# A change to a kernel

A Trainium2 kernel in Tile for eight cores. Each change is traced through the code before it is run; then its result is given, and at the end why.

## The inputs

From the reference program:

~~~python
kernel_name = 'mk_decoder_preln_d1_seqx_r4_de9f5f'
~~~

The reference program's inputs, by name, type and shape, before any split over the cores:

~~~text
x: bfloat16 [16, 128, 256]
ctx_512: bfloat16 [16, 128, 128]
L0_attn_Wq: bfloat16 [8, 16, 256, 64]
L0_attn_bq: bfloat16 [8, 16, 64]
L0_attn_Wk: bfloat16 [8, 16, 256, 64]
L0_attn_bk: bfloat16 [8, 16, 64]
L0_attn_Wv: bfloat16 [8, 16, 256, 64]
L0_attn_bv: bfloat16 [8, 16, 64]
L0_attn_Wo: bfloat16 [8, 1024, 256]
L0_attn_bo: bfloat16 [8, 256]
L0_attn_ln1_s: bfloat16 [8, 256]
L0_attn_ln1_b: bfloat16 [8, 256]
L0_attn_W1: bfloat16 [8, 256, 1024]
L0_attn_b1: bfloat16 [8, 1024]
L0_attn_W2: bfloat16 [8, 1024, 256]
L0_attn_b2: bfloat16 [8, 256]
L0_attn_ln2_s: bfloat16 [8, 256]
L0_attn_ln2_b: bfloat16 [8, 256]
L0_xattn_Wq: bfloat16 [256, 256]
L0_xattn_bq: bfloat16 [256]
L0_xattn_Wk: bfloat16 [128, 256]
L0_xattn_bk: bfloat16 [256]
L0_xattn_Wv: bfloat16 [128, 256]
L0_xattn_bv: bfloat16 [256]
L0_xattn_Wo: bfloat16 [256, 256]
L0_xattn_bo: bfloat16 [256]
L0_ffn_gate_w: bfloat16 [8, 256]
L0_ffn_shared_gate: bfloat16 [512, 256]
L0_ffn_shared_up: bfloat16 [512, 256]
L0_ffn_shared_down: bfloat16 [256, 512]
L0_ffn_r_gate: bfloat16 [8, 512, 256]
L0_ffn_r_up: bfloat16 [8, 512, 256]
L0_ffn_r_down: bfloat16 [8, 256, 512]
~~~

## The kernel

This version passes the check below. Parts that the changes do not touch are left out, as marked.

~~~python
from contextlib import ExitStack
import concourse.bass as bass
import concourse.tile as tile
from concourse import mybir
from concourse.masks import make_identity
from concourse.kernels.custom_comms.mesh import tile_mesh_allgather_device
A = mybir.AluOpType
AF = mybir.ActivationFunctionType
F32 = mybir.dt.float32
BF = mybir.dt.bfloat16
X = mybir.AxisListType.X
NL = 8
# ... lines 13 to 19 left out
def kernel(tc, ins, outs):
    nc = tc.nc
    ins = {k: v[:] for k, v in ins.items()}
    outs = [o[:] for o in outs]
    with (
        nc.allow_low_precision(reason="bf16 matmul operands"),
        tc.tile_pool(name="const", bufs=1) as cp,
        tc.tile_pool(name="wts", bufs=2) as wp,
        tc.tile_pool(name="act", bufs=2) as ap,
        tc.tile_pool(name="moe", bufs=1) as mp,
# ... lines 30 to 33 left out
def body(tc, nc, ins, outs, cp, wp, ap, mp, es):
    V, S, G, T, D = nc.vector, nc.scalar, nc.gpsimd, nc.tensor, nc.sync
    P = {}
    def pools(k):
        if k:
            es.pop_all().close()
        if k:
            P["acc"] = es.enter_context(tc.tile_pool(name="ps3", bufs=1, space=bass.MemoryType.PSUM))
        P["ps"] = es.enter_context(tc.tile_pool(name=f"ps{k}", bufs=5 if k else 6, space=bass.MemoryType.PSUM))
        P["ps2"] = es.enter_context(tc.tile_pool(name=f"psb{k}", bufs=2, space=bass.MemoryType.PSUM))
    pools(0)
    def big():
        return P["ps"].tile([128, 512], F32, name="big")
    def small(shape, dt=F32):
        return P["ps2"].tile(shape, dt, name="sm")
    def bigx(shape, dt=F32):
        return P["ps"].tile(shape, dt, name="big")
# ... lines 51 to 65 left out
    def load_w(l, w, part):
# ... lines 67 to 74 left out
        else:
            t = wp.tile([128, 2, 1024], BF, name="W1")
            D.dma_start(t[:], ins["L0_attn_W1"][l].rearrange("(t p) n -> p t n", p=128))
            w["W1"] = t
# ... lines 79 to 131 left out
    def tp(xh):
        pt = small([128, 2, 128], BF)
# ... lines 134 to 164 left out
    def pcols():
        pcol_ps = small([128, 128], BF)
# ... lines 167 to 193 left out
    x1, x2, X_ = {}, {}, {0: {}, 1: {}}
# ... lines 195 to 206 left out
    def pfK(c, b, l, w):
# ... lines 208 to 210 left out
    def pfQ(c, b, l, w):
        c["q"] = prefF(16 + l, brow)
    @op
    def pfW(c, b, l, w):
# ... lines 215 to 250 left out
    def sa(c, b, l, w):
        c["s"] = small([128, 16])
# ... lines 253 to 259 left out
    def sk(c, b, l, w):
        c["sk"] = ap.tile([128, 8], F32, name="sk")
        V.tensor_scalar_max(c["sk"][:], c["s"][:, 0:8], 1e-30)
    @op
    def lng(c, b, l, w):
        c["lng"] = ap.tile([128, 8], F32, name="lng")
        S.activation(c["lng"][:], c["sk"][:], AF.Ln, scale=1e6)
    @op
    def LG(c, b, l, w):
        S.preload_act_table_set(GELU)
    @op
    def LE(c, b, l, w):
# ... lines 272 to 282 left out
    def z2(c, b, l, w, j):
        c["z2", j] = ap.tile([128, 4, 128], F32, name="z2")
        G.tensor_tensor(c["z2", j][:], c["zs", j][:].rearrange("p (a t) -> p a t", a=4),
                        c["lng"][:, 4 * j:4 * j + 4].unsqueeze(2).broadcast_to([128, 4, 128]), A.add)
# ... lines 287 to 295 left out
    def rk(c, b, l, w):
        c["rk"] = ap.tile([128, 8], F32, name="rk")
        V.reciprocal(c["rk"][:], c["sk"][:])
    @op
    def c1(c, b, l, w):
        c["c1"] = ap.tile([128, 8], F32, name="c1")
        V.scalar_tensor_tensor(c["c1"][:], c["s"][:, 8:16], 0.5, c["rk"][:], A.mult, A.mult)
    @op
    def ch(c, b, l, w):
        c["ch"] = ap.tile([128, 8], F32, name="ch")
        V.tensor_add(c["ch"][:], c["c1"][:], bvh[:, l * 8:(l + 1) * 8])
    @op
    def cb(c, b, l, w):
        c["chb"] = ap.tile([128, 3], BF, name="chb")
        V.tensor_add(c["chb"][:], c["c1"][:, 5:8], bvh[:, l * 8 + 5:l * 8 + 8])
    @opj(range(8))
    def at(c, b, l, w, f):
# ... lines 313 to 315 left out
        if f < 4:
            G.tensor_scalar(o, i, 1.0, c["ch"][:, f:f + 1], A.add, A.mult)
        elif f == 4:
            V.scalar_tensor_tensor(o, i, 1.0, c["ch"][:, 4:5].broadcast_to([128, 128]), A.add, A.mult)
        else:
            S.activation(o, i, AF.Copy, scale=c["ch"][:, f:f + 1])
    @op
    def yob(c, b, l, w):
        c["yo"] = small([128, 256])
        c["nw"] = 0
        mm(c["yo"][:], sel(32 + l), brow2[:, 0:256], start=True, stop=False)
    @op
    def yo(c, b, l, w):
        for f in range(5, 8):
            mm(c["yo"][:], c["chb"][:, f - 5:f - 4].broadcast_to([128, 128]), w["Wo"][:, f, :], start=False, stop=False)
        c["nw"] += 1
    @opj(range(8))
    def w(c, b, l, w, f):
        c["nw"] += 1
        mm(c["yo"][:], c["att"][:, f, :], w["Wo"][:, f, :], start=False, stop=(c["nw"] == 9))
    @op
    def gx(c, b, l, w):
        c["gx"] = ap.tile([128, 256], F32, name="g", bufs=3)
        S.activation(c["gx"][:], c["yo"][:], AF.Gelu_apprx_tanh)
# ... lines 340 to 372 left out
    O["ex"] = lambda c, b, l, w: c.update(x2T=evac(c["pt"]))
    def ey(c, b, l, w):
        xT[b] = evac(c["pt"])
    O["ey"] = ey
    @opj((0, 1))
    def W_(c, b, l, w, j):
        mainF(c["hp"][j], w["W1"], c["x2T"], j)
    for j_ in (0, 1):
        O[f"W{j_}"] = O[f"W_{j_}"]
    def gh(j, i):
        def f(c, b, l, w):
            if "h" not in c:
                c["h"] = ap.tile([128, 8, 128], BF, name="hT")
            S.activation(c["h"][:, j * 4 + 2 * i:j * 4 + 2 * i + 2, :],
                         c["hp"][j][:].rearrange("p (a t) -> p a t", a=4)[:, 2 * i:2 * i + 2, :], AF.Gelu_apprx_tanh)
        return f
    def yh(j, i):
        def f(c, b, l, w):
            for q in (4 * j + 2 * i, 4 * j + 2 * i + 1):
                c["ny"] += 1
                mm(c["y"][:], c["h"][:, q, :], w["W2"][:, q, :], start=False, stop=(c["ny"] == 8))
        return f
    @op
    def yb(c, b, l, w):
        c["y"] = small([128, 256])
        c["ny"] = 0
        mm(c["y"][:], sel(40 + l), brow2[:, 0:256], start=True, stop=False)
    for j_ in range(2):
        for i_ in range(2):
            O[f"g{j_}{'ab'[i_]}"] = gh(j_, i_)
            O[f"y{j_}{'ab'[i_]}"] = yh(j_, i_)
    @op
    def gy(c, b, l, w):
        c["gy"] = ap.tile([128, 256], F32, name="g", bufs=3)
        S.activation(c["gy"][:], c["y"][:], AF.Gelu_apprx_tanh)
    @op
    def x1_(c, b, l, w):
        x1[b] = ap.tile([128, 256], F32, name="x1")
        V.scalar_tensor_tensor(x1[b][:], c["lt"][:], c["rs"][:], x0b[b][:], A.mult, A.add)
    def bs(c, b, l, w):
        bn(c, x1[b][:], 1e-5)
        ag(c)
    def ps(c, b, l, w):
        pw(c)
        X_[b]["st"] = (c["mv"], c["rs"])
    O["x1"], O["bs"], O["ps"] = O["x1"] if "x1" in O else x1_, bs, ps
    extras = {}
    def run_extra(n, slot):
        for f in extras.get((n, slot), ()):
            f()
    kblk, vaug, XW = {}, {}, {}
    pc2 = cp.tile([128, 128], F32, name="pc2")
    identf = cp.tile([128, 128], F32, name="identf")
    prio = cp.tile([128, 8], F32, name="prio")
    nms = [cp.tile([128, 128], BF, name=f"nm{b}") for b in range(2)]
    scps = [cp.tile([128, 128], BF, name=f"scp{b}") for b in range(2)]
    hmask = cp.tile([128, 8], F32, name="hmask")
    rows2 = cp.tile([128, 128], BF, name="rows2")
    x0b = {}
    def xdma():
        G.memset(rows2[:], 0.0)
        for i, n in enumerate(("bq", "bk", "bv")):
            D.dma_start(rows2[2 * i:2 * i + 2, :], ins["L0_xattn_" + n].rearrange("(r c) -> r c", c=128))
        for kt in range(2):
            D.dma_start(rows2[8 + 8 * kt:16 + 8 * kt, :], ins["L0_ffn_gate_w"][:, kt * 128:(kt + 1) * 128])
        for nm_, shp, src in (("ctx", [128, 2, 128], ins["ctx_512"].rearrange("b p d -> p b d")),
                              ("xwk", [128, 256], ins["L0_xattn_Wk"]),
                              ("xwv", [128, 256], ins["L0_xattn_Wv"]),
                              ("xwq", [128, 2, 256], ins["L0_xattn_Wq"].rearrange("(t p) n -> p t n", p=128)),
                              ("xwo", [128, 2, 256], ins["L0_xattn_Wo"].rearrange("(t p) n -> p t n", p=128))):
            t = cp.tile(shp, BF, name=nm_)
            D.dma_start(t[:], src)
            XW[nm_] = t
    def xmisc():
        hm1 = cp.tile([128, 8], F32, name="hm1")
        G.memset(hm1[:], 1.0)
        G.affine_select(out=hm1[:], in_=hm1[:], pattern=[[-16, 8]], compare_op=A.is_ge, fill=0.0, base=0, channel_multiplier=1)
        G.affine_select(out=hmask[:], in_=hm1[:], pattern=[[16, 8]], compare_op=A.is_ge, fill=0.0, base=15, channel_multiplier=-1)
        G.tensor_copy(identf[:], ident[:])
        for e in range(8):
            G.memset(prio[:, e:e + 1], float(8 - e))
# ... lines 454 to 471 stand in the diff
        kb = cp.tile([128, 8, 128], BF, name=f"kblk{b}{t}")
        G.tensor_mul(kb[:], kT[:].unsqueeze(1).broadcast_to([128, 8, 128]), hmask[:].unsqueeze(2).broadcast_to([128, 8, 128]))
        kblk[b, t] = kb
# ... lines 475 to 481 stand in the diff
    def mkx0b(b):
        t = ap.tile([128, 256], F32, name="x0b")
        G.tensor_add(t[:], W[NL - 1]["lnb"][:, 3, :], x0[:, b, :])
        x0b[b] = t
    EW = []
    def loadT(t, src, colsn):
        return [lambda kt=kt: D.dma_start_transpose(t[:, kt, :], src[:, kt * 128:(kt + 1) * 128]) for kt in range(colsn // 128)]
    hold = {}
    def expert_w(e):
        p = ("L0_ffn_shared_gate", "L0_ffn_shared_up", "L0_ffn_shared_down") if e == 0 else ("L0_ffn_r_gate", "L0_ffn_r_up", "L0_ffn_r_down")
        sg, su, sd = (ins[n] if e == 0 else ins[n][e - 1] for n in p)
        if e < 5:
            gu = mp.tile([128, 4, 512], BF, name=f"gu{e}")
            wd = mp.tile([128, 4, 256], BF, name=f"dd{e}")[:]
        else:
            gu = wp.tile([128, 4, 512], BF, name=("Wk", "Wq", "Wv", "Wo")[e - 5])
            if e % 2:
                hold["d"] = wp.tile([128, 8, 256], BF, name="W1" if e == 5 else "W2")
            wd = hold["d"][:, 0:4, :] if e % 2 else hold["d"][:, 4:8, :]
        wg, wu = gu[:, 0:2, :], gu[:, 2:4, :]
        EW.append((wg, wu, wd))
        return loadT(wg, sg, 256) + loadT(wu, su, 256) + loadT(wd, sd, 512)
    tq = []
    def early(k):
        def go():
            for _ in range(k):
                if not tq and len(EW) < 5:
                    tq.extend(expert_w(len(EW)))
                if tq:
                    tq.pop(0)()
        return go
    def late():
        for e in range(len(EW), 9):
            tq.extend(expert_w(e))
        while tq:
            tq.pop(0)()
    ex = extras
    ex[0, "dma"] = [xdma]
    for n in range(2, 14):
        ex[n, "dma"] = [early(4)]
    ex[14, "dma"] = [late]
    ex[2, "end"] = [xmisc]
    ex[3, "end"] = [lambda: xctx(0), lambda: xk(0, 0)]
    ex[4, "end"] = [lambda: xctx(1), lambda: xk(0, 1)]
    ex[5, "end"] = [lambda: xk(1, 0), lambda: xv(0)]
# ... lines 527 to 601 stand in the diff
            for k in range(3):
                load_w(n // 2 + 1, W[n // 2 + 1], k)
        run_extra(n, "dma")
    begin(0)
    for name in order:
        o, n = name.split(":")
        n = int(n)
        if name == "sa:0":
            pcols()
        O[o](C[n], n % 2, n // 2, W[n // 2])
        if o == "zx":
            run_extra(n, "end")
            if n + 1 < 2 * NL:
                begin(n + 1)
    pools(1)
    accs = P["acc"].tile([128, 2, 256], F32, name="acc")
    def warm(n):
        for _ in range(n):
            mm(accs[:].rearrange("p a d -> p (a d)"), ident[:], brow2[:, 0:512], start=True, stop=True)
    K = {}
    XS = {"A": X_[0], "B": X_[1]}
    def stats_v(z, eps):
        st = sts[eps].pop(0)
        sts[eps].append(st)
        V.bn_stats(st[:, 0:6], z)
        mv = ap.tile([128, 2], F32, name="mv", bufs=6)
        V.bn_aggr(mv[:], st[:])
        return mv
    def stats_p(mv):
        rs = ap.tile([128, 1], F32, name="rs", bufs=6)
        G.tensor_tensor(rs[:], mv[:, 1:2], mhalf[:], A.pow)
        return rs
    def sb(name, shape, dt=F32, **kw):
        return ap.tile(shape, dt, name=name, **kw)
    s, lw = XS["B"], W[NL - 1]
    lb = lw["lnb"]
    def bz():
        s["z"] = stt[1]["z"]
        s["mv"] = stats_v(s["z"][:], 1e-6)
    def bp():
        s["rs"] = stats_p(s["mv"])
    def bl():
        s["lt"] = ln_a(s["z"][:], s["mv"], 0, lb)
    def bx():
        s["xh"] = ln_b(s["lt"], s["rs"], 0, lb)
    def bt():
        s["pt"] = tp(s["xh"])
    def be():
        xT[1] = evac(s["pt"])
    def br():
        res[1] = resid(s["lt"], s["rs"], 0, lb)
    def bh():
        s["hp"] = prefF(24 + NL - 1, brow2)
    def bm(j):
        mainF(s["hp"][j], lw["W1"], xT[1], j)
    def bg(j):
        if j == 0:
            s["h"] = sb("hT", [128, 8, 128], BF)
        S.activation(s["h"][:, j * 4:(j + 1) * 4, :], s["hp"][j][:].rearrange("p (a t) -> p a t", a=4), AF.Gelu_apprx_tanh)
    def by(j):
        if j == 0:
            s["y2"] = small([128, 256])
            mm(s["y2"][:], sel(40 + NL - 1), brow2[:, 0:256], start=True, stop=False)
        for f in range(4 * j, 4 * j + 4):
            mm(s["y2"][:], s["h"][:, f, :], lw["W2"][:, f, :], start=False, stop=(f == 7))
    def gy():
        s["gy"] = sb("g", [128, 256], bufs=3)
        S.activation(s["gy"][:], s["y2"][:], AF.Gelu_apprx_tanh)
    def bz2():
        z = sb("z", [128, 256], bufs=4)
        V.tensor_add(z[:], s["gy"][:], res[1][:])
        s["z"] = z
    def bs2():
        s["mv"] = stats_v(s["z"][:], 1e-6)
    def bl2():
        s["lt"] = ln_a(s["z"][:], s["mv"], 2, lb)
    def bx1():
        t = sb("x1", [128, 256])
        V.scalar_tensor_tensor(t[:], s["lt"][:], s["rs"][:], x0b[1][:], A.mult, A.add)
        x1[1] = t
    def bst():
        s["mv"] = stats_v(x1[1][:], 1e-5)
    def bps():
        s["st"] = (s["mv"], stats_p(s["mv"]))
    K.update(bz=bz, bp=bp, bl=bl, bx=bx, bt=bt, be=be, br=br, bh=bh, bm0=lambda: bm(0), bm1=lambda: bm(1),
             bg0=lambda: bg(0), bg1=lambda: bg(1), by0=lambda: by(0), by1=lambda: by(1), gy=gy, bz2=bz2, bs2=bs2,
# ... lines 688 to 695 left out
    def batch(p, b):
# ... lines 697 to 703 left out
        def _():
            s["xh"] = xhat(x1[b][:], *s["st"])
# ... lines 706 to 712 left out
        def _():
            s["qp"] = small([128, 2, 128])
# ... lines 715 to 738 left out
        def _():
            s["np"] = small([128, 128], BF)
# ... lines 741 to 752 left out
        def ex(g):
            s["pT", g] = sb("pT", [128, 512], BF, bufs=4)
            S.activation(s["pT", g][:], s["s2", g][:], AF.Exp, scale=0.25)
        def av(g):
            if g == 0:
                s["av"] = small([128, 16, 17])
            for h in range(4):
                mm(s["av"][:, g * 4 + h, :], s["pT", g][:, h * 128:(h + 1) * 128], vaug[b][:, g * 4 + h, :], start=True, stop=True)
        for g in range(4):
            K[f"{p}s2{g}"] = lambda g=g: s2(g)
            K[f"{p}ex{g}"] = lambda g=g: ex(g)
# ... lines 764 to 773 left out
        def _():
            s["op"] = small([128, 2, 128], BF)
# ... lines 776 to 785 left out
        def _():
            s["yx"] = small([128, 256])
# ... lines 788 to 791 left out
        def _():
            x2[b] = sb("x2", [128, 256])
            V.tensor_add(x2[b][:], s["yx"][:], x1[b][:])
# ... lines 795 to 797 left out
        @put("p2")
# ... lines 799 to 805 left out
        def _():
            s["pf"] = small([128, 2, 128])
# ... lines 808 to 818 left out
        def _():
            s["lg"] = small([128, 8])
# ... lines 821 to 842 left out
        def _():
            s["sp"] = small([128, 128], BF)
            T.transpose(s["sp"][:], scps[b][:], ident[:])
        @put("sT")
        def _():
            s["scT"] = sb("scT", [128, 128], BF)
            V.tensor_copy(s["scT"][:], s["sp"][:])
            s["xes"] = [wp.tile([128, 4, 2, 128], BF, name=("W1", "W2")[b] if q else ("Wq", "Wk")[b]) for q in range(2)]
# ... lines 851 to 905 left out
    order = (
        "bz Axh bh w4 bl Atp w1 Aev Aq Aqa bp br bx bt be Asc10 "
        "bm0 bg0 Aqv Asc00 Amx10 Asc11 bm1 bg1 Amx11 Asc01 Amx00 by0 by1 gy EL Amx01 "
        "Ang Anp w1 Anm As21 Aex1 As20 As23 As22 Aex0 Aav0 Aav1 bz2 bs2 bp2 bl2 "
        "bx1 bst bps Aex3 Aav3 w1 Aex2 Aav2 w3 Ars Ao Aop Bxh Aoa Btp Aov "
        "Ay Bev Ax2 Ab2 Bq w1 Bqa Bsc10 w1 Bqv Bsc00 Bsc01 Bmx10 Ap2 Axn Bmx00 "
        "Apf Axf Axb Bmx01 Bsc11 w1 Bmx11 Alg Am Au0 Bng Ae2 Bnp w1 Bnm Bs21 "
# ... lines 913 to 927 left out
~~~

## The check

Each version is built for the chip and then run in the instruction-level simulator with its race detector on. The run must end, and the outputs must be finite and agree with the reference within bounds. A version can fail by a data race, a semaphore race, a deadlock, NaN or inf, wrong values, a read of memory that it has not written, or a refusal by the build. The simulator fills memory that was never written with NaN and refuses most reads of bytes that still belong to an earlier tile. Tile gives a tile its slot at its first write; tiles of one tag take their slots in the order in which the code first writes them, while other ready work may be reordered; a deadlock over slots is found when the kernel is built.

## Change 1, to the kernel above

~~~diff
--- before.py
+++ after.py
@@ -454,18 +454,18 @@
         for b in range(2):
             G.memset(nms[b][:], 0.0)
             G.memset(scps[b][:], 0.0)
-        p2 = bigx([128, 128], BF)
+        p2 = small([128, 128], BF)
         T.transpose(p2[:], rows2[:], ident[:])
         V.tensor_copy(pc2[:], p2[:])
     cTs = {}
     def xctx(b):
-        cps = bigx([128, 128], BF)
+        cps = small([128, 128], BF)
         T.transpose(cps[:], XW["ctx"][:, b, :], ident[:])
         cT = ap.tile([128, 128], BF, name="cT")
         V.tensor_copy(cT[:], cps[:])
         cTs[b] = cT
     def xk(b, t):
-        kp = bigx([128, 128])
+        kp = small([128, 128])
         mm(kp[:], XW["xwk"][:, t * 128:(t + 1) * 128], cTs[b][:], start=True, stop=True)
         kT = ap.tile([128, 128], F32, name="kT")
         V.tensor_scalar_add(kT[:], kp[:], pc2[:, 2 + t:3 + t])
@@ -475,7 +475,7 @@
     def xv(b):
         va = cp.tile([128, 16, 17], BF, name=f"vaug{b}")
         G.memset(va[:], 1.0)
-        vp = bigx([128, 256])
+        vp = small([128, 256])
         mm(vp[:], cTs[b][:], XW["xwv"][:], start=True, stop=True)
         V.tensor_copy(va[:, :, 0:16], vp[:].rearrange("p (h d) -> p h d", h=16))
         vaug[b] = va
@@ -527,75 +527,75 @@
     ex[6, "end"] = [lambda: xk(1, 1), lambda: xv(1)]
     ex[14, "end"] = [lambda: mkx0b(0), lambda: mkx0b(1)]
     order = (
-        "pfK:0 pfQ:0 K0:0 e0:0 K1:0 ph0:0 e1:0 ph1:0 Q0:0 Q1:0 a0:0 a1:0 lq0:0 V0:0 lq1:0 sa:0 sb:0 pp0:0 sk:0 zs0:0 "
-        "V1:0 lng:0 LG:0 sp0:0 zs1:0 z20:0 pp1:0 z21:0 rk:0 th0:0 sp1:0 pfK:1 c1:0 ch:0 cb:0 yob:0 at0:0 yo:0 th1:0 at1:0 "
-        "at2:0 at5:0 at4:0 w1:0 w0:0 at3:0 at6:0 w2:0 w5:0 at7:0 w3:0 w6:0 w4:0 w7:0 pfQ:1 gx:0 K0:1 LE:1 zx:0 bx:0 "
-        "K1:1 agx:0 Q0:1 lx:0 px:0 e0:1 Q1:1 hx:0 qx:0 e1:1 V0:1 ph0:1 a0:1 tx:0 ph1:1 a1:1 sa:1 pp0:1 lq0:1 sb:1 "
-        "pfW:0 lq1:1 sk:1 ex:0 V1:1 zs0:1 lng:1 LG:1 sp0:1 W0:0 zs1:1 z20:1 W1:0 pp1:1 yb:0 rx:0 rk:1 g0a:0 sp1:1 g0b:0 "
-        "y0a:0 c1:1 g1a:0 z21:1 ch:1 y0b:0 cb:1 g1b:0 y1a:0 th0:1 y1b:0 pfK:2 gy:0 at0:1 th1:1 yob:1 zy:0 at1:1 yo:1 at2:1 "
-        "by:0 at5:1 w1:1 w0:1 at3:1 at6:1 w2:1 agy:0 at4:1 w5:1 at7:1 py:0 ly:0 w3:1 w6:1 w4:1 w7:1 hy:0 qy:0 gx:1 "
-        "ty:0 LE:2 zx:1 pfQ:2 ey:0 bx:1 K0:2 agx:1 lx:1 px:1 K1:2 e0:2 Q0:2 hx:1 qx:1 e1:2 ph0:2 Q1:2 a0:2 ry:0 "
-        "ph1:2 V0:2 a1:2 tx:1 lq0:2 sa:2 pp0:2 sb:2 pfW:1 lq1:2 sk:2 V1:2 ex:1 zs0:2 lng:2 LG:2 sp0:2 W0:1 zs1:2 z20:2 "
-        "W1:1 pp1:2 yb:1 g0a:1 rx:1 rk:2 sp1:2 g0b:1 y0a:1 g1a:1 c1:2 z21:2 y0b:1 ch:2 g1b:1 cb:2 y1a:1 th0:2 y1b:1 pfK:3 "
-        "gy:1 at0:2 th1:2 yob:2 zy:1 at1:2 yo:2 at2:2 by:1 at5:2 w1:2 w0:2 at3:2 at6:2 w2:2 agy:1 at4:2 w5:2 at7:2 py:1 "
-        "ly:1 w3:2 w6:2 w4:2 w7:2 hy:1 qy:1 gx:2 ty:1 LE:3 zx:2 pfQ:3 ey:1 bx:2 K0:3 agx:2 lx:2 px:2 K1:3 e0:3 "
-        "Q0:3 hx:2 qx:2 e1:3 ph0:3 Q1:3 a0:3 ry:1 ph1:3 V0:3 a1:3 tx:2 lq0:3 sa:3 pp0:3 sb:3 pfW:2 lq1:3 sk:3 V1:3 "
-        "ex:2 zs0:3 lng:3 LG:3 sp0:3 W0:2 zs1:3 z20:3 W1:2 pp1:3 yb:2 g0a:2 rx:2 rk:3 sp1:3 g0b:2 y0a:2 g1a:2 c1:3 z21:3 "
-        "y0b:2 ch:3 g1b:2 cb:3 y1a:2 th0:3 y1b:2 pfK:4 gy:2 at0:3 th1:3 yob:3 zy:2 at1:3 yo:3 at2:3 by:2 at5:3 w1:3 w0:3 "
-        "at3:3 at6:3 w2:3 agy:2 at4:3 w5:3 at7:3 py:2 ly:2 w3:3 w6:3 w4:3 w7:3 hy:2 qy:2 gx:3 ty:2 LE:4 zx:3 pfQ:4 "
-        "ey:2 bx:3 K0:4 agx:3 lx:3 px:3 K1:4 e0:4 Q0:4 hx:3 qx:3 e1:4 ph0:4 Q1:4 a0:4 ry:2 ph1:4 V0:4 a1:4 tx:3 "
-        "lq0:4 sa:4 pp0:4 sb:4 pfW:3 lq1:4 sk:4 V1:4 ex:3 zs0:4 lng:4 LG:4 sp0:4 W0:3 zs1:4 z20:4 W1:3 pp1:4 yb:3 g0a:3 "
-        "rx:3 rk:4 sp1:4 g0b:3 y0a:3 g1a:3 c1:4 z21:4 y0b:3 ch:4 g1b:3 cb:4 y1a:3 th0:4 y1b:3 pfK:5 gy:3 at0:4 th1:4 yob:4 "
-        "zy:3 at1:4 yo:4 at2:4 by:3 at5:4 w1:4 w0:4 at3:4 at6:4 w2:4 agy:3 at4:4 w5:4 at7:4 py:3 ly:3 w3:4 w6:4 w4:4 "
-        "w7:4 hy:3 qy:3 gx:4 ty:3 LE:5 zx:4 pfQ:5 ey:3 bx:4 K0:5 agx:4 lx:4 px:4 K1:5 e0:5 Q0:5 hx:4 qx:4 e1:5 "
-        "ph0:5 Q1:5 a0:5 ry:3 ph1:5 V0:5 a1:5 tx:4 lq0:5 sa:5 pp0:5 sb:5 pfW:4 lq1:5 sk:5 V1:5 ex:4 zs0:5 lng:5 LG:5 "
-        "sp0:5 W0:4 zs1:5 z20:5 W1:4 pp1:5 yb:4 g0a:4 rx:4 rk:5 sp1:5 g0b:4 y0a:4 g1a:4 c1:5 z21:5 y0b:4 ch:5 g1b:4 cb:5 "
-        "y1a:4 th0:5 y1b:4 pfK:6 gy:4 at0:5 th1:5 yob:5 zy:4 at1:5 yo:5 at2:5 by:4 at5:5 w1:5 w0:5 at3:5 at6:5 w2:5 agy:4 "
-        "at4:5 w5:5 at7:5 py:4 ly:4 w3:5 w6:5 w4:5 w7:5 hy:4 qy:4 gx:5 ty:4 LE:6 zx:5 pfQ:6 ey:4 bx:5 K0:6 agx:5 "
-        "lx:5 px:5 K1:6 e0:6 Q0:6 hx:5 qx:5 e1:6 ph0:6 Q1:6 a0:6 ry:4 ph1:6 V0:6 a1:6 tx:5 lq0:6 sa:6 pp0:6 sb:6 "
-        "pfW:5 lq1:6 sk:6 V1:6 ex:5 zs0:6 lng:6 LG:6 sp0:6 W0:5 zs1:6 z20:6 W1:5 pp1:6 yb:5 g0a:5 rx:5 rk:6 sp1:6 g0b:5 "
-        "y0a:5 g1a:5 c1:6 z21:6 y0b:5 ch:6 g1b:5 cb:6 y1a:5 th0:6 y1b:5 pfK:7 gy:5 at0:6 th1:6 yob:6 zy:5 at1:6 yo:6 at2:6 "
-        "by:5 at5:6 w1:6 w0:6 at3:6 at6:6 w2:6 agy:5 at4:6 w5:6 at7:6 py:5 ly:5 w3:6 w6:6 w4:6 w7:6 hy:5 qy:5 gx:6 "
-        "ty:5 LE:7 zx:6 pfQ:7 ey:5 bx:6 K0:7 agx:6 lx:6 px:6 K1:7 e0:7 Q0:7 hx:6 qx:6 e1:7 ph0:7 Q1:7 a0:7 ry:5 "
-        "ph1:7 V0:7 a1:7 tx:6 lq0:7 sa:7 pp0:7 sb:7 pfW:6 lq1:7 sk:7 V1:7 ex:6 zs0:7 lng:7 LG:7 sp0:7 W0:6 zs1:7 z20:7 "
-        "W1:6 pp1:7 yb:6 g0a:6 rx:6 rk:7 sp1:7 g0b:6 y0a:6 g1a:6 c1:7 z21:7 y0b:6 ch:7 g1b:6 cb:7 y1a:6 th0:7 y1b:6 pfK:8 "
-        "gy:6 at0:7 th1:7 yob:7 zy:6 at1:7 yo:7 at2:7 by:6 at5:7 w1:7 w0:7 at3:7 at6:7 w2:7 agy:6 at4:7 w5:7 at7:7 py:6 "
-        "ly:6 w3:7 w6:7 w4:7 w7:7 hy:6 qy:6 gx:7 ty:6 LE:8 zx:7 pfQ:8 ey:6 bx:7 K0:8 agx:7 lx:7 px:7 K1:8 e0:8 "
-        "Q0:8 hx:7 qx:7 e1:8 ph0:8 Q1:8 a0:8 ry:6 ph1:8 V0:8 a1:8 tx:7 lq0:8 sa:8 pp0:8 sb:8 pfW:7 lq1:8 sk:8 V1:8 "
-        "ex:7 zs0:8 lng:8 LG:8 sp0:8 W0:7 zs1:8 z20:8 W1:7 pp1:8 yb:7 g0a:7 rx:7 rk:8 sp1:8 g0b:7 y0a:7 g1a:7 c1:8 z21:8 "
-        "y0b:7 ch:8 g1b:7 cb:8 y1a:7 th0:8 y1b:7 pfK:9 gy:7 at0:8 th1:8 yob:8 zy:7 at1:8 yo:8 at2:8 by:7 at5:8 w1:8 w0:8 "
-        "at3:8 at6:8 w2:8 agy:7 at4:8 w5:8 at7:8 py:7 ly:7 w3:8 w6:8 w4:8 w7:8 hy:7 qy:7 gx:8 ty:7 LE:9 zx:8 pfQ:9 "
-        "ey:7 bx:8 K0:9 agx:8 lx:8 px:8 K1:9 e0:9 Q0:9 hx:8 qx:8 e1:9 ph0:9 Q1:9 a0:9 ry:7 ph1:9 V0:9 a1:9 tx:8 "
-        "lq0:9 sa:9 pp0:9 sb:9 pfW:8 lq1:9 sk:9 V1:9 ex:8 zs0:9 lng:9 LG:9 sp0:9 W0:8 zs1:9 z20:9 W1:8 pp1:9 yb:8 g0a:8 "
-        "rx:8 rk:9 sp1:9 g0b:8 y0a:8 g1a:8 c1:9 z21:9 y0b:8 ch:9 g1b:8 cb:9 y1a:8 th0:9 y1b:8 pfK:10 gy:8 at0:9 th1:9 yob:9 "
-        "zy:8 at1:9 yo:9 at2:9 by:8 at5:9 w1:9 w0:9 at3:9 at6:9 w2:9 agy:8 at4:9 w5:9 at7:9 py:8 ly:8 w3:9 w6:9 w4:9 "
-        "w7:9 hy:8 qy:8 gx:9 ty:8 LE:10 zx:9 pfQ:10 ey:8 bx:9 K0:10 agx:9 lx:9 px:9 K1:10 e0:10 Q0:10 hx:9 qx:9 e1:10 "
-        "ph0:10 Q1:10 a0:10 ry:8 ph1:10 V0:10 a1:10 tx:9 lq0:10 sa:10 pp0:10 sb:10 pfW:9 lq1:10 sk:10 V1:10 ex:9 zs0:10 lng:10 LG:10 "
-        "sp0:10 W0:9 zs1:10 z20:10 W1:9 pp1:10 yb:9 g0a:9 rx:9 rk:10 sp1:10 g0b:9 y0a:9 g1a:9 c1:10 z21:10 y0b:9 ch:10 g1b:9 cb:10 "
-        "y1a:9 th0:10 y1b:9 pfK:11 gy:9 at0:10 th1:10 yob:10 zy:9 at1:10 yo:10 at2:10 by:9 at5:10 w1:10 w0:10 at3:10 at6:10 w2:10 agy:9 "
-        "at4:10 w5:10 at7:10 py:9 ly:9 w3:10 w6:10 w4:10 w7:10 hy:9 qy:9 gx:10 ty:9 LE:11 zx:10 pfQ:11 ey:9 bx:10 K0:11 agx:10 "
-        "lx:10 px:10 K1:11 e0:11 Q0:11 hx:10 qx:10 e1:11 ph0:11 Q1:11 a0:11 ry:9 ph1:11 V0:11 a1:11 tx:10 lq0:11 sa:11 pp0:11 sb:11 "
-        "pfW:10 lq1:11 sk:11 V1:11 ex:10 zs0:11 lng:11 LG:11 sp0:11 W0:10 zs1:11 z20:11 W1:10 pp1:11 yb:10 g0a:10 rx:10 rk:11 sp1:11 g0b:10 "
-        "y0a:10 g1a:10 c1:11 z21:11 y0b:10 ch:11 g1b:10 cb:11 y1a:10 th0:11 y1b:10 pfK:12 gy:10 at0:11 th1:11 yob:11 zy:10 at1:11 yo:11 at2:11 "
-        "by:10 at5:11 w1:11 w0:11 at3:11 at6:11 w2:11 agy:10 at4:11 w5:11 at7:11 py:10 ly:10 w3:11 w6:11 w4:11 w7:11 hy:10 qy:10 gx:11 "
-        "ty:10 LE:12 zx:11 pfQ:12 ey:10 bx:11 K0:12 agx:11 lx:11 px:11 K1:12 e0:12 Q0:12 hx:11 qx:11 e1:12 ph0:12 Q1:12 a0:12 ry:10 "
-        "ph1:12 V0:12 a1:12 tx:11 lq0:12 sa:12 pp0:12 sb:12 pfW:11 lq1:12 sk:12 V1:12 ex:11 zs0:12 lng:12 LG:12 sp0:12 W0:11 zs1:12 z20:12 "
-        "W1:11 pp1:12 yb:11 g0a:11 rx:11 rk:12 sp1:12 g0b:11 y0a:11 g1a:11 c1:12 z21:12 y0b:11 ch:12 g1b:11 cb:12 y1a:11 th0:12 y1b:11 pfK:13 "
-        "gy:11 at0:12 th1:12 yob:12 zy:11 at1:12 yo:12 at2:12 by:11 at5:12 w1:12 w0:12 at3:12 at6:12 w2:12 agy:11 at4:12 w5:12 at7:12 py:11 "
-        "ly:11 w3:12 w6:12 w4:12 w7:12 hy:11 qy:11 gx:12 ty:11 LE:13 zx:12 pfQ:13 ey:11 bx:12 K0:13 agx:12 lx:12 px:12 K1:13 e0:13 "
-        "Q0:13 hx:12 qx:12 e1:13 ph0:13 Q1:13 a0:13 ry:11 ph1:13 V0:13 a1:13 tx:12 lq0:13 sa:13 pp0:13 sb:13 pfW:12 lq1:13 sk:13 V1:13 "
-        "ex:12 zs0:13 lng:13 LG:13 sp0:13 W0:12 zs1:13 z20:13 W1:12 pp1:13 yb:12 g0a:12 rx:12 rk:13 sp1:13 g0b:12 y0a:12 g1a:12 c1:13 z21:13 "
-        "y0b:12 ch:13 g1b:12 cb:13 y1a:12 th0:13 y1b:12 pfK:14 gy:12 at0:13 th1:13 yob:13 zy:12 at1:13 yo:13 at2:13 by:12 at5:13 w1:13 w0:13 "
-        "at3:13 at6:13 w2:13 agy:12 at4:13 w5:13 at7:13 py:12 ly:12 w3:13 w6:13 w4:13 w7:13 hy:12 qy:12 gx:13 ty:12 LE:14 zx:13 pfQ:14 "
-        "ey:12 bx:13 K0:14 agx:13 lx:13 px:13 K1:14 e0:14 Q0:14 hx:13 qx:13 e1:14 ph0:14 Q1:14 a0:14 ry:12 ph1:14 V0:14 a1:14 tx:13 "
-        "lq0:14 sa:14 pp0:14 sb:14 pfW:13 lq1:14 sk:14 V1:14 ex:13 zs0:14 lng:14 LG:14 sp0:14 W0:13 zs1:14 z20:14 W1:13 pp1:14 yb:13 g0a:13 "
-        "rx:13 rk:14 sp1:14 g0b:13 y0a:13 g1a:13 c1:14 z21:14 y0b:13 ch:14 g1b:13 cb:14 y1a:13 th0:14 y1b:13 pfK:15 gy:13 at0:14 th1:14 yob:14 "
-        "zy:13 at1:14 yo:14 at2:14 by:13 at5:14 w1:14 w0:14 at3:14 at6:14 w2:14 agy:13 at4:14 w5:14 at7:14 py:13 ly:13 w3:14 w6:14 w4:14 "
-        "w7:14 hy:13 qy:13 gx:14 ty:13 LE:15 zx:14 pfQ:15 ey:13 bx:14 K0:15 agx:14 lx:14 px:14 K1:15 e0:15 Q0:15 hx:14 qx:14 e1:15 "
-        "ph0:15 Q1:15 a0:15 ry:13 ph1:15 V0:15 a1:15 tx:14 lq0:15 sa:15 pp0:15 sb:15 pfW:14 lq1:15 sk:15 V1:15 ex:14 zs0:15 lng:15 LG:15 "
-        "sp0:15 W0:14 zs1:15 z20:15 W1:14 pp1:15 yb:14 g0a:14 rx:14 rk:15 sp1:15 g0b:14 y0a:14 g1a:14 c1:15 z21:15 y0b:14 ch:15 g1b:14 cb:15 "
-        "y1a:14 th0:15 y1b:14 yob:15 yo:15 gy:14 at0:15 th1:15 zy:14 at1:15 at2:15 by:14 at5:15 w1:15 w0:15 at3:15 at6:15 w2:15 agy:14 at4:15 "
-        "w5:15 at7:15 py:14 ly:14 w3:15 w6:15 w4:15 w7:15 x1:14 gx:15 bs:14 zx:15 ps:14 "
+        "pfK:0 pfQ:0 K0:0 e0:0 K1:0 ph0:0 e1:0 ph1:0 Q0:0 Q1:0 a0:0 sa:0 sb:0 a1:0 sk:0 lq0:0 V0:0 lq1:0 zs0:0 lng:0 "
+        "LG:0 pp0:0 z20:0 V1:0 zs1:0 sp0:0 pp1:0 th0:0 z21:0 rk:0 sp1:0 pfK:1 c1:0 ch:0 th1:0 cb:0 yob:0 at3:0 pfQ:1 at2:0 "
+        "at7:0 at4:0 yo:0 at0:0 at5:0 w2:0 at1:0 at6:0 w7:0 w0:0 w3:0 w4:0 w5:0 w6:0 w1:0 pfW:0 gx:0 K0:1 LE:1 zx:0 "
+        "K1:1 bx:0 agx:0 Q0:1 e0:1 lx:0 px:0 Q1:1 e1:1 qx:0 ph0:1 a0:1 hx:0 V0:1 a1:1 rx:0 ph1:1 lq0:1 tx:0 sa:1 "
+        "ex:0 lq1:1 sb:1 V1:1 sk:1 pp0:1 lng:1 yb:0 W0:0 LG:1 zs0:1 W1:0 pp1:1 z20:1 sp0:1 g0a:0 zs1:1 g0b:0 sp1:1 g1b:0 "
+        "y0a:0 g1a:0 y0b:0 rk:1 z21:1 th0:1 y1b:0 c1:1 ch:1 y1a:0 cb:1 pfK:2 gy:0 at3:1 yob:1 th1:1 zy:0 pfQ:2 at2:1 by:0 "
+        "at0:1 yo:1 at7:1 at1:1 at5:1 agy:0 w2:1 at4:1 w7:1 py:0 at6:1 ly:0 w0:1 w3:1 w4:1 w5:1 w6:1 qy:0 hy:0 w1:1 "
+        "gx:1 ty:0 pfW:1 LE:2 ey:0 ry:0 zx:1 K0:2 bx:1 K1:2 e0:2 agx:1 lx:1 px:1 Q0:2 e1:2 ph0:2 qx:1 Q1:2 a0:2 "
+        "hx:1 V0:2 a1:2 ph1:2 rx:1 tx:1 lq0:2 sa:2 ex:1 sb:2 V1:2 lq1:2 sk:2 pp0:2 yb:1 lng:2 W0:1 LG:2 zs0:2 W1:1 "
+        "pp1:2 z20:2 sp0:2 g0a:1 zs1:2 g0b:1 sp1:2 y0a:1 g1b:1 y0b:1 rk:2 g1a:1 z21:2 y1b:1 c1:2 th0:2 ch:2 y1a:1 cb:2 pfK:3 "
+        "gy:1 at3:2 yob:2 th1:2 zy:1 pfQ:3 at2:2 at0:2 by:1 yo:2 at7:2 at1:2 at5:2 agy:1 w2:2 at4:2 w7:2 py:1 at6:2 ly:1 "
+        "w0:2 w3:2 w4:2 w5:2 w6:2 qy:1 hy:1 w1:2 gx:2 ty:1 pfW:2 LE:3 ey:1 ry:1 zx:2 K0:3 bx:2 K1:3 e0:3 agx:2 "
+        "lx:2 px:2 Q0:3 e1:3 ph0:3 qx:2 Q1:3 a0:3 hx:2 V0:3 a1:3 ph1:3 rx:2 tx:2 lq0:3 sa:3 ex:2 sb:3 V1:3 lq1:3 "
+        "sk:3 pp0:3 yb:2 lng:3 W0:2 LG:3 zs0:3 W1:2 pp1:3 z20:3 sp0:3 g0a:2 zs1:3 g0b:2 sp1:3 y0a:2 g1b:2 y0b:2 rk:3 g1a:2 "
+        "z21:3 y1b:2 c1:3 th0:3 ch:3 y1a:2 cb:3 pfK:4 gy:2 at3:3 yob:3 th1:3 zy:2 pfQ:4 at2:3 at0:3 by:2 yo:3 at7:3 at1:3 "
+        "at5:3 agy:2 w2:3 at4:3 w7:3 py:2 at6:3 ly:2 w0:3 w3:3 w4:3 w5:3 w6:3 qy:2 hy:2 w1:3 gx:3 ty:2 pfW:3 LE:4 "
+        "ey:2 ry:2 zx:3 K0:4 bx:3 K1:4 e0:4 agx:3 lx:3 px:3 Q0:4 e1:4 ph0:4 qx:3 Q1:4 a0:4 hx:3 V0:4 a1:4 ph1:4 "
+        "rx:3 tx:3 lq0:4 sa:4 ex:3 sb:4 V1:4 lq1:4 sk:4 pp0:4 yb:3 lng:4 W0:3 LG:4 zs0:4 W1:3 pp1:4 z20:4 sp0:4 g0a:3 "
+        "zs1:4 g0b:3 sp1:4 y0a:3 g1b:3 y0b:3 rk:4 g1a:3 z21:4 y1b:3 c1:4 th0:4 ch:4 y1a:3 cb:4 pfK:5 gy:3 at3:4 yob:4 th1:4 "
+        "zy:3 pfQ:5 at2:4 at0:4 by:3 yo:4 at7:4 at1:4 at5:4 agy:3 w2:4 at4:4 w7:4 py:3 at6:4 ly:3 w0:4 w3:4 w4:4 w5:4 "
+        "w6:4 qy:3 hy:3 w1:4 gx:4 ty:3 pfW:4 LE:5 ey:3 ry:3 zx:4 K0:5 bx:4 K1:5 e0:5 agx:4 lx:4 px:4 Q0:5 e1:5 "
+        "ph0:5 qx:4 Q1:5 a0:5 hx:4 V0:5 a1:5 ph1:5 rx:4 tx:4 lq0:5 sa:5 ex:4 sb:5 V1:5 lq1:5 sk:5 pp0:5 yb:4 lng:5 "
+        "W0:4 LG:5 zs0:5 W1:4 pp1:5 z20:5 sp0:5 g0a:4 zs1:5 g0b:4 sp1:5 y0a:4 g1b:4 y0b:4 rk:5 g1a:4 z21:5 y1b:4 c1:5 th0:5 "
+        "ch:5 y1a:4 cb:5 pfK:6 gy:4 at3:5 yob:5 th1:5 zy:4 pfQ:6 at2:5 at0:5 by:4 yo:5 at7:5 at1:5 at5:5 agy:4 w2:5 at4:5 "
+        "w7:5 py:4 at6:5 ly:4 w0:5 w3:5 w4:5 w5:5 w6:5 qy:4 hy:4 w1:5 gx:5 ty:4 pfW:5 LE:6 ey:4 ry:4 zx:5 K0:6 "
+        "bx:5 K1:6 e0:6 agx:5 lx:5 px:5 Q0:6 e1:6 ph0:6 qx:5 Q1:6 a0:6 hx:5 V0:6 a1:6 ph1:6 rx:5 tx:5 lq0:6 sa:6 "
+        "ex:5 sb:6 V1:6 lq1:6 sk:6 pp0:6 yb:5 lng:6 W0:5 LG:6 zs0:6 W1:5 pp1:6 z20:6 sp0:6 g0a:5 zs1:6 g0b:5 sp1:6 y0a:5 "
+        "g1b:5 y0b:5 rk:6 g1a:5 z21:6 y1b:5 c1:6 th0:6 ch:6 y1a:5 cb:6 pfK:7 gy:5 at3:6 yob:6 th1:6 zy:5 pfQ:7 at2:6 at0:6 "
+        "by:5 yo:6 at7:6 at1:6 at5:6 agy:5 w2:6 at4:6 w7:6 py:5 at6:6 ly:5 w0:6 w3:6 w4:6 w5:6 w6:6 qy:5 hy:5 w1:6 "
+        "gx:6 ty:5 pfW:6 LE:7 ey:5 ry:5 zx:6 K0:7 bx:6 K1:7 e0:7 agx:6 lx:6 px:6 Q0:7 e1:7 ph0:7 qx:6 Q1:7 a0:7 "
+        "hx:6 V0:7 a1:7 ph1:7 rx:6 tx:6 lq0:7 sa:7 ex:6 sb:7 V1:7 lq1:7 sk:7 pp0:7 yb:6 lng:7 W0:6 LG:7 zs0:7 W1:6 "
+        "pp1:7 z20:7 sp0:7 g0a:6 zs1:7 g0b:6 sp1:7 y0a:6 g1b:6 y0b:6 rk:7 g1a:6 z21:7 y1b:6 c1:7 th0:7 ch:7 y1a:6 cb:7 pfK:8 "
+        "gy:6 at3:7 yob:7 th1:7 zy:6 pfQ:8 at2:7 at0:7 by:6 yo:7 at7:7 at1:7 at5:7 agy:6 w2:7 at4:7 w7:7 py:6 at6:7 ly:6 "
+        "w0:7 w3:7 w4:7 w5:7 w6:7 qy:6 hy:6 w1:7 gx:7 ty:6 pfW:7 LE:8 ey:6 ry:6 zx:7 K0:8 bx:7 K1:8 e0:8 agx:7 "
+        "lx:7 px:7 Q0:8 e1:8 ph0:8 qx:7 Q1:8 a0:8 hx:7 V0:8 a1:8 ph1:8 rx:7 tx:7 lq0:8 sa:8 ex:7 sb:8 V1:8 lq1:8 "
+        "sk:8 pp0:8 yb:7 lng:8 W0:7 LG:8 zs0:8 W1:7 pp1:8 z20:8 sp0:8 g0a:7 zs1:8 g0b:7 sp1:8 y0a:7 g1b:7 y0b:7 rk:8 g1a:7 "
+        "z21:8 y1b:7 c1:8 th0:8 ch:8 y1a:7 cb:8 pfK:9 gy:7 at3:8 yob:8 th1:8 zy:7 pfQ:9 at2:8 at0:8 by:7 yo:8 at7:8 at1:8 "
+        "at5:8 agy:7 w2:8 at4:8 w7:8 py:7 at6:8 ly:7 w0:8 w3:8 w4:8 w5:8 w6:8 qy:7 hy:7 w1:8 gx:8 ty:7 pfW:8 LE:9 "
+        "ey:7 ry:7 zx:8 K0:9 bx:8 K1:9 e0:9 agx:8 lx:8 px:8 Q0:9 e1:9 ph0:9 qx:8 Q1:9 a0:9 hx:8 V0:9 a1:9 ph1:9 "
+        "rx:8 tx:8 lq0:9 sa:9 ex:8 sb:9 V1:9 lq1:9 sk:9 pp0:9 yb:8 lng:9 W0:8 LG:9 zs0:9 W1:8 pp1:9 z20:9 sp0:9 g0a:8 "
+        "zs1:9 g0b:8 sp1:9 y0a:8 g1b:8 y0b:8 rk:9 g1a:8 z21:9 y1b:8 c1:9 th0:9 ch:9 y1a:8 cb:9 pfK:10 gy:8 at3:9 yob:9 th1:9 "
+        "zy:8 pfQ:10 at2:9 at0:9 by:8 yo:9 at7:9 at1:9 at5:9 agy:8 w2:9 at4:9 w7:9 py:8 at6:9 ly:8 w0:9 w3:9 w4:9 w5:9 "
+        "w6:9 qy:8 hy:8 w1:9 gx:9 ty:8 pfW:9 LE:10 ey:8 ry:8 zx:9 K0:10 bx:9 K1:10 e0:10 agx:9 lx:9 px:9 Q0:10 e1:10 "
+        "ph0:10 qx:9 Q1:10 a0:10 hx:9 V0:10 a1:10 ph1:10 rx:9 tx:9 lq0:10 sa:10 ex:9 sb:10 V1:10 lq1:10 sk:10 pp0:10 yb:9 lng:10 "
+        "W0:9 LG:10 zs0:10 W1:9 pp1:10 z20:10 sp0:10 g0a:9 zs1:10 g0b:9 sp1:10 y0a:9 g1b:9 y0b:9 rk:10 g1a:9 z21:10 y1b:9 c1:10 th0:10 "
+        "ch:10 y1a:9 cb:10 pfK:11 gy:9 at3:10 yob:10 th1:10 zy:9 pfQ:11 at2:10 at0:10 by:9 yo:10 at7:10 at1:10 at5:10 agy:9 w2:10 at4:10 "
+        "w7:10 py:9 at6:10 ly:9 w0:10 w3:10 w4:10 w5:10 w6:10 qy:9 hy:9 w1:10 gx:10 ty:9 pfW:10 LE:11 ey:9 ry:9 zx:10 K0:11 "
+        "bx:10 K1:11 e0:11 agx:10 lx:10 px:10 Q0:11 e1:11 ph0:11 qx:10 Q1:11 a0:11 hx:10 V0:11 a1:11 ph1:11 rx:10 tx:10 lq0:11 sa:11 "
+        "ex:10 sb:11 V1:11 lq1:11 sk:11 pp0:11 yb:10 lng:11 W0:10 LG:11 zs0:11 W1:10 pp1:11 z20:11 sp0:11 g0a:10 zs1:11 g0b:10 sp1:11 y0a:10 "
+        "g1b:10 y0b:10 rk:11 g1a:10 z21:11 y1b:10 c1:11 th0:11 ch:11 y1a:10 cb:11 pfK:12 gy:10 at3:11 yob:11 th1:11 zy:10 pfQ:12 at2:11 at0:11 "
+        "by:10 yo:11 at7:11 at1:11 at5:11 agy:10 w2:11 at4:11 w7:11 py:10 at6:11 ly:10 w0:11 w3:11 w4:11 w5:11 w6:11 qy:10 hy:10 w1:11 "
+        "gx:11 ty:10 pfW:11 LE:12 ey:10 ry:10 zx:11 K0:12 bx:11 K1:12 e0:12 agx:11 lx:11 px:11 Q0:12 e1:12 ph0:12 qx:11 Q1:12 a0:12 "
+        "hx:11 V0:12 a1:12 ph1:12 rx:11 tx:11 lq0:12 sa:12 ex:11 sb:12 V1:12 lq1:12 sk:12 pp0:12 yb:11 lng:12 W0:11 LG:12 zs0:12 W1:11 "
+        "pp1:12 z20:12 sp0:12 g0a:11 zs1:12 g0b:11 sp1:12 y0a:11 g1b:11 y0b:11 rk:12 g1a:11 z21:12 y1b:11 c1:12 th0:12 ch:12 y1a:11 cb:12 pfK:13 "
+        "gy:11 at3:12 yob:12 th1:12 zy:11 pfQ:13 at2:12 at0:12 by:11 yo:12 at7:12 at1:12 at5:12 agy:11 w2:12 at4:12 w7:12 py:11 at6:12 ly:11 "
+        "w0:12 w3:12 w4:12 w5:12 w6:12 qy:11 hy:11 w1:12 gx:12 ty:11 pfW:12 LE:13 ey:11 ry:11 zx:12 K0:13 bx:12 K1:13 e0:13 agx:12 "
+        "lx:12 px:12 Q0:13 e1:13 ph0:13 qx:12 Q1:13 a0:13 hx:12 V0:13 a1:13 ph1:13 rx:12 tx:12 lq0:13 sa:13 ex:12 sb:13 V1:13 lq1:13 "
+        "sk:13 pp0:13 yb:12 lng:13 W0:12 LG:13 zs0:13 W1:12 pp1:13 z20:13 sp0:13 g0a:12 zs1:13 g0b:12 sp1:13 y0a:12 g1b:12 y0b:12 rk:13 g1a:12 "
+        "z21:13 y1b:12 c1:13 th0:13 ch:13 y1a:12 cb:13 pfK:14 gy:12 at3:13 yob:13 th1:13 zy:12 pfQ:14 at2:13 at0:13 by:12 yo:13 at7:13 at1:13 "
+        "at5:13 agy:12 w2:13 at4:13 w7:13 py:12 at6:13 ly:12 w0:13 w3:13 w4:13 w5:13 w6:13 qy:12 hy:12 w1:13 gx:13 ty:12 pfW:13 LE:14 "
+        "ey:12 ry:12 zx:13 K0:14 bx:13 K1:14 e0:14 agx:13 lx:13 px:13 Q0:14 e1:14 ph0:14 qx:13 Q1:14 a0:14 hx:13 V0:14 a1:14 ph1:14 "
+        "rx:13 tx:13 lq0:14 sa:14 ex:13 sb:14 V1:14 lq1:14 sk:14 pp0:14 yb:13 lng:14 W0:13 LG:14 zs0:14 W1:13 pp1:14 z20:14 sp0:14 g0a:13 "
+        "zs1:14 g0b:13 sp1:14 y0a:13 g1b:13 y0b:13 rk:14 g1a:13 z21:14 y1b:13 c1:14 th0:14 ch:14 y1a:13 cb:14 pfK:15 gy:13 at3:14 yob:14 th1:14 "
+        "zy:13 pfQ:15 at2:14 at0:14 by:13 yo:14 at7:14 at1:14 at5:14 agy:13 w2:14 at4:14 w7:14 py:13 at6:14 ly:13 w0:14 w3:14 w4:14 w5:14 "
+        "w6:14 qy:13 hy:13 w1:14 gx:14 ty:13 pfW:14 LE:15 ey:13 ry:13 zx:14 K0:15 bx:14 K1:15 e0:15 agx:14 lx:14 px:14 Q0:15 e1:15 "
+        "ph0:15 qx:14 Q1:15 a0:15 hx:14 V0:15 a1:15 ph1:15 rx:14 tx:14 lq0:15 sa:15 ex:14 sb:15 V1:15 lq1:15 sk:15 pp0:15 yb:14 lng:15 "
+        "W0:14 LG:15 zs0:15 W1:14 pp1:15 z20:15 sp0:15 g0a:14 zs1:15 g0b:14 sp1:15 y0a:14 g1b:14 y0b:14 rk:15 g1a:14 z21:15 y1b:14 c1:15 th0:15 "
+        "ch:15 y1a:14 cb:15 yob:15 yo:15 gy:14 at3:15 th1:15 zy:14 at2:15 at0:15 by:14 at7:15 w2:15 at1:15 at5:15 agy:14 at4:15 w7:15 py:14 "
+        "at6:15 w0:15 ly:14 w3:15 w4:15 w5:15 w6:15 x1:14 w1:15 gx:15 bs:14 zx:15 ps:14 "
     ).split()
     def begin(n):
         if n % 2 == 0 and n // 2 + 1 < NL:
~~~

### Trace

1. The diff, in order.
- `xmisc`: `p2` moves from `bigx` (tag `big`, 6 banks before `pools(1)`) to `small` (tag `sm`, 2 banks). Shape [128,128] BF is unchanged.
- `xctx`: `cps` moves the same way.
- `xk`: `kp`, [128,128] F32, moves the same way.
- `xv`: `vp`, [128,256] F32, moves the same way.
- `order`: the string is rewritten for all 16 half-layers. `pfQ:n+1` and `pfW:n` now precede `zx:n` in the steady state, `ry:n` moves before `zx:n+1`, `rx:n` before `ex:n`, `at3` comes first among the `at` ops, the `w` order changes, and `sa:0 sb:0` now precede `a1:0`.

2. Size and legality of the moved tiles. `vp` is 256*4 = 1024 bytes, `kp` 512, and `p2` and `cps` 256, all within one 2 KiB bank. TensorE writes them and VectorE reads them. A bf16 transpose output is contiguous and even in length, the form in which the Trainium skill's PSUM page says each element lands at its own address. The pools total 6+2 = 8 banks, as before.

3. Do two `sm` slots suffice? Holders in the string are `tx`→`ex`, `sa`→`c1` (which reads `s[:,8:16]`), `yb`→`gy`, `yob`→`gx`, `ty`→`ey`, plus `pcol_ps` at `sa:0`.
- n=0: `pcols()` runs, then `sa:0` takes `s`, freed at `c1:0`. `yob:0` follows `c1:0`, and `gx:0` frees it before `tx:0`.
- n=1: `tx:0`, `sa:1` (two live), `ex:0` frees one, `yb:0` (two live). `c1:1` frees `s` and `gy:0` frees `y`. Then `yob:1` comes after `gy:0`. `gx:1` precedes `ty:0`.
- Middle, n=8: `tx:7 lq0:8 sa:8 ex:7 ... yb:7 ... c1:8 ... gy:7 at3:8 yob:8 ... gx:8 ty:7 ... ey:7 ry:7 zx:8`. The maximum is two.
- Last: `tx:14 lq0:15 sa:15 ex:14 ... yb:14 ... c1:15 ... yob:15 yo:15 gy:14`. Here `yob:15` comes before `gy:14`, but `s` of 15 was released at `c1:15`, so `y` and `yo` are the two. No cycle.

4. Do the extras now clash there? They run after `zx:n`, n = 2 to 6. At `zx:2`, `yo` was last read by `gx:2`, `pt` of `ty:1` by `ey:1`, `y` by `gy:1`, and `s` by `c1:2`. Zero are held. `xk(1,0)` then `xv(0)` at n=5 each write, copy and release before the next `sm` tile `tx:5`. Every release needs only a VectorE read that depends on the matmul and on `pc2`, `cT` or `va`, all written earlier. `pc2` is written at n=2, before `xk(0,0)` at n=3.

5. Big slots: `pfK:2` and `pfQ:2` precede `pfW:1`. `prefF` yields an indexed pair for `hp`, taken as a pair for k and q as well. At `zx:1` that is 2+2+2 = 6, all banks. Would an extra needing a `big` slot hang? None remains on `bigx`, which is what hunk 1 removed.
The next claimant may be `V0:2`, after `K0:2 K1:2 e0:2 ... e1:2 ph0:2 ... a0:2 hx:1`. By then k[0] has its printed consumers `e0`, `ph0` behind it, which leaves a slot. By `V1:2`, `ph1:2` is past too, so q(2)+hp(2)+V(2) = 6 even if q is still held. The bodies of `e`, `ph`, `a`, `V`, `zs` and `pp` are left out, so a further holder cannot be excluded; none is visible.
At n=1 `V0:1` follows `ph0:1 a0:1`, which gives the same count.

6. `at3` before `at0`: who creates `c["att"]`? Lines 313 to 315 are left out. A creation tied to `f == 0` would fail when the string is traced, while a "not in c" test, as `gh` has, would not. The printed lines do not decide it. The counter-based `stop` in `w` is order-free.

7. The `w` group. n=0: `yob:0` starts it (`start=True`, `nw=0`), `yo:0` makes nw=1, then `w2 w7 w0 w3 w4 w5 w6 w1`. The eighth gives nw=9, so the stop falls on `w1`. Each `w` follows its `at`: at6 precedes w7, w0 and the rest. n=15: `at7 w2 at1 at5 at4 w7 at6 w0 w3 w4 w5 w6 w1` also ends at 9, with `yo:15` first. `cb` precedes `yo` and `ch` precedes every `at`.

8. The `th`/`at` order. `at3:1` comes after `th0:1` and before `th1:1`, and `at7:1`, `at5:1`, `at4:1` come after `th1:1`. At n=0 both `th` ops precede all `at` ops. `z20:0` follows `zs0:0` and `lng:0`; `z21:0` follows `zs1:0`.

9. The feed-forward group. n=0: `yb W0 W1 g0a g0b g1b y0a g1a y0b y1b y1a`. `g0a` creates `h`. `y1b` follows `g1b` and `y1a` follows `g1a`. `ny` reaches 8 inside `y1a`, so the stop is on the last matmul. `pfW:0` precedes `W0:0`, and `ex:0` gives `x2T` before it.

10. Residuals. `ry:0` now precedes `zx:1`. Could it overwrite what `zx:1` needs? The two are different streams, and `ry:0` serves stream 0, whose next reader is `zx:2`. For slots: `ry:1` lives to `zx:3`, `rx:2` to `zy:2`, and `ry:2` is written after `zy:2`, so two live at most. The pool's default is 2 and a tile takes a free slot. `rx` follows `lx px`, and `ry` follows `ly`, `py`. Both shorten the life of `r1`.

11. `sa:0 sb:0` before `a1:0`. Does `s` need `a1`? The bodies are left out. Printed readers use `s` only for `sk` and `c1`, and every `a` follows a `Q`, whereas `ph0`, `ph1` of the K side precede `sa:0`. This points to sums over the K side; it stays open but unsupported as a fault. `pcols` only moves earlier and feeds the later `bvh`.

12. Weights and tail. `begin(2)` still follows `zx:1`. `pfQ:2` before it reads `brow`, not a tile of W[1], and `pfK:2` already stood that early in the old string. `x1:14` follows `zx:14` (`mkx0b`) and `ly:14`; `bs:14` and `ps:14` follow in order.

13. Forecast. No certain fault stands. The riskiest new access is the extras' use of the two `sm` banks; `gx:n` and `ey:n-1` before `zx:n` close it. Remaining risks are the unseen creation of `att` (build), an extra `big` holder at `V0` (deadlock), and the unseen body of `sa`. The forecast is a pass.

Verdict before the run: it passes the check (chance of passing: 82 in 100).

### Result

The version passed the check.

## Why change 1 passed

A near version deadlocked:

~~~text
concourse.bass_interp.DeadlockException: Deadlock detected!
Tile big_869 (needed by I-870, InstMatmult from kernel.py::458) is waiting for a slot of tag 'big' (without tag= or offset=, a tile's tag is its name) of pool 'ps0' (bufs=6); all of that tag's slots are held by big_777, big_779, big_791, big_796, big_835, big_840.
Tile Wk_1093 (needed by I-1094, InstDMACopy from kernel.py::63) is waiting for a slot of tag 'Wk' (without tag= or offset=, a tile's tag is its name) of pool 'wts' (bufs=2); all of that tag's slots are held by Wk_223, Wk_619.
If the tiles on a line above must be live at the same time, raise bufs= for their tag or give some of them another tag.
[cut]
~~~

From that version to this one:

~~~diff
--- before.py
+++ after.py
@@ -455,10 +455,10 @@
             G.memset(nms[b][:], 0.0)
             G.memset(scps[b][:], 0.0)
-        p2 = bigx([128, 128], BF)
+        p2 = small([128, 128], BF)
         T.transpose(p2[:], rows2[:], ident[:])
         V.tensor_copy(pc2[:], p2[:])
     cTs = {}
     def xctx(b):
-        cps = bigx([128, 128], BF)
+        cps = small([128, 128], BF)
         T.transpose(cps[:], XW["ctx"][:, b, :], ident[:])
         cT = ap.tile([128, 128], BF, name="cT")
@@ -466,5 +466,5 @@
         cTs[b] = cT
     def xk(b, t):
-        kp = bigx([128, 128])
+        kp = small([128, 128])
         mm(kp[:], XW["xwk"][:, t * 128:(t + 1) * 128], cTs[b][:], start=True, stop=True)
         kT = ap.tile([128, 128], F32, name="kT")
@@ -476,5 +476,5 @@
         va = cp.tile([128, 16, 17], BF, name=f"vaug{b}")
         G.memset(va[:], 1.0)
-        vp = bigx([128, 256])
+        vp = small([128, 256])
         mm(vp[:], cTs[b][:], XW["xwv"][:], start=True, stop=True)
         V.tensor_copy(va[:, :, 0:16], vp[:].rearrange("p (h d) -> p h d", h=16))
~~~

The tightest place is the `big` tag, with six slots before `pools(1)`. In the new order `pfK:3`, `pfQ:3` and `pfW:2` all stand before `zx:2`, while `K0:3`, `e0:3` and `W0:2` stand after it. Taking each prefill as a pair, six tiles are live when `run_extra(n, "end")` calls `xmisc`. The passing version writes `p2 = small([128, 128], BF)`, so this transpose needs an `sm` slot. Both are free there: `gx:2` and `ey:1` precede `zx:2`.

The near version has `p2 = bigx(...)`. Its message names `big_869`, needed by an InstMatmult at that transpose, and lists six holders. Those are likely the three pairs, because their readers are written later. Why the scheduler did not run those readers first is not printed. The `Wk_1093` wait is likely downstream.

The same three prefills stand before `zx:3` to `zx:6`, so `cps`, `kp` and `vp` likely needed the same move; a version moving only `p2` was not run. The old order had only `pfK:3` outstanding at `zx:2`, which protected `bigx` there. The deciding rule, that a tile waits while its tag's slots are all held, comes from the message.

On a chip. No chip run of this version is shown, and a pass in the simulator leaves that open.

The trace in hindsight. The forecast was right. Step 5 decided it: it counted 2+2+2 = 6 at `zx:1` and asked whether an extra on `big` would hang; step 4 showed both `sm` slots free at `zx:2`. The same six recur at `zx:2`, where the first PSUM extra runs. Step 5 has one false phrase, "None remains on `bigx`, which is what hunk 1 removed": hunk 1 removes `p2`, `cps` and `kp`, while `vp` leaves `bigx` in the second hunk.

The pair size in step 5, `att` creation in step 6, the `sa` body in step 11 and the residual tag in step 10 rested on left-out lines. The pass settles that none of them fails this check, including the feared further `big` holder at `V0`.

To carry over. When an order change moves long-lived prefills ahead of a hook, count the live tiles of each PSUM tag at that hook against its `bufs`. Check that the hook's temporaries use a tag whose slots are released by operations written before it.
